# A change to a kernel

A Trainium2 kernel in raw Bass. Each change is traced through the code before it is run; then its result is given, and at the end why.

## The inputs

From the reference program:

~~~python
kernel_name = 'mk_cond_resid_d4_seqx_r2_d5ba03'
~~~

The reference program's inputs, by name, type and shape:

~~~text
x: float32 [32, 128, 512]
cond_256: float32 [32, 128]
mask_SxS_bk1: bool [128, 128]
L0_cond_Wqkv: float32 [1536, 512]
L0_cond_bqkv: float32 [1536]
L0_cond_Wout: float32 [512, 512]
L0_cond_bout: float32 [512]
L0_cond_Wc1: float32 [512, 640]
L0_cond_bc1: float32 [512]
L0_cond_Wc2: float32 [16, 512]
L0_cond_bc2: float32 [16]
L0_cond_We1: float32 [512, 128]
L0_cond_be1: float32 [512]
L0_cond_We2: float32 [512, 512]
L0_cond_be2: float32 [512]
L0_cond_ln_g: float32 [512]
L0_cond_ln_b: float32 [512]
L1_cond_Wq: float32 [512, 512]
L1_cond_Wk: float32 [512, 512]
L1_cond_Wv: float32 [512, 512]
L1_cond_Wo: float32 [512, 512]
L1_cond_rms_scale: float32 [512]
L1_cond_Wc: float32 [1024, 128]
L1_cond_bc: float32 [1024]
L2_cond_Wq: float32 [512, 512]
L2_cond_Wk: float32 [512, 512]
L2_cond_Wv: float32 [512, 512]
L2_cond_Wo: float32 [512, 512]
L2_cond_g1w: float32 [512, 128]
L2_cond_g1b: float32 [512]
L2_cond_b1w: float32 [512, 128]
L2_cond_b1b: float32 [512]
L2_cond_g2w: float32 [512, 128]
L2_cond_g2b: float32 [512]
L2_cond_b2w: float32 [512, 128]
L2_cond_b2b: float32 [512]
L2_cond_gate_w: float32 [2048, 512]
L2_cond_hid_w: float32 [2048, 512]
L2_cond_out_w: float32 [512, 2048]
L3_cond_q_right: float32 [4, 128]
L3_cond_spectral_gate: float32 [1, 1, 1, 128]
~~~

## The kernel

This version passes the check below. Parts that the changes do not touch are left out, as marked.

~~~python
from contextlib import ExitStack
import numpy as np
import concourse.bass as bass
from concourse import mybir
ALU = mybir.AluOpType
ACT = mybir.ActivationFunctionType
F32 = mybir.dt.float32
F32R = mybir.dt.float32r
F16 = mybir.dt.float16
BF16 = mybir.dt.bfloat16
AX_X = mybir.AxisListType.X
P = 128
B = 32
E = 512
CH = E // P
# ... lines 16 to 18 left out
T = 256
NB = T // P
G = B // NB
# ... lines 22 to 24 left out
FT = 512
# ... lines 26 to 38 left out
def positive(value):
    return not (isinstance(value, int) and value <= 0)
# ... lines 41 to 48 left out
class Splitter:
    def __init__(self, nc, hold, tag, loads, stage, stage_of=None):
        self.nc, self.loads, self.stage = nc, loads, stage
        self.stage_of = [n % len(stage) for n in range(len(loads))] if stage_of is None else stage_of
        self.before = [[m for m in range(n) if self.stage_of[m] == self.stage_of[n]] for n in range(len(loads))]
        self.loaded = [held(nc, hold, f"{tag}_w_loaded{n}") for n in range(len(stage))]
        self.high_done = held(nc, hold, f"{tag}_w_high")
        self.low_done = held(nc, hold, f"{tag}_w_low")
    def tile(self, n):
        return self.stage[self.stage_of[n]][:, 0:self.loads[n][0].shape[1]]
    def load(self, sp, n):
        if self.before[n]:
            sp.wait_ge(self.low_done, self.before[n][-1] + 1)
        sp.dma_start(self.tile(n), self.loads[n][0]).then_inc(self.loaded[self.stage_of[n]], 16)
# ... lines 63 to 65 left out
    def low(self, dve, n):
        _, high, low = self.loads[n]
        dve.wait_ge(self.high_done, n + 1)
        self.nc.vector.tensor_tensor(low, self.tile(n), f32(high), ALU.subtract).then_inc(self.low_done, 1)
def flat3(t):
    return t[:].rearrange("p c e -> p (c e)")
def prepare(nc, hold, k, a, weights):
    with ExitStack() as ctx:
        def sb(name, shape, dt=F32):
            return ctx.enter_context(nc.sbuf_tensor("prep_" + name, shape, dt))
        def sem(name):
            return held(nc, hold, "prep_" + name)
# ... lines 78 to 104 left out
        ps = [ctx.enter_context(nc.psum_tensor(f"prep_ps{n}", [P, 512], F32)) for n in range(8)]
        ws = Splitter(nc, hold, "prep", weights, [sb(f"stage{n}", [P, CH * E]) for n in range(2)])
        small_loaded, e2_loaded, late_loaded = sem("small_loaded"), sem("e2_loaded"), sem("late_loaded")
        cond_done, fp_done, gb_done, turn_done, logits_done, c_done, field_done = (
            sem(n) for n in ("cond_done", "fp_done", "gb_done", "turn_done", "logits_done", "c_done", "field_done"))
        exp_done, relu_done, root_done, deviation_done, soft_done = (sem(n) for n in ("exp_done", "relu_done", "root_done", "deviation_done", "soft_done"))
        silu_done, squares_done, variance_done, fp_normed, fp_turned, logits_shifted, field_scaled = (
            sem(n) for n in ("silu_done", "squares_done", "variance_done", "fp_normed", "fp_turned", "logits_shifted", "field_scaled"))
        dve_step = sem("dve_step")
# ... lines 114 to 118 left out
        def _(sp):
            for dst, src in small:
                sp.dma_start(dst, src).then_inc(small_loaded, 16)
            sp.dma_start(w_e2[:], a["w_e2"]).then_inc(e2_loaded, 16)
            for dst, src in late:
                sp.dma_start(dst, src).then_inc(late_loaded, 16)
            for n in range(len(weights)):
                ws.load(sp, n)
# ... lines 127 to 163 left out
        def _(act):
# ... lines 165 to 167 left out
            for c in range(CH):
                last = nc.scalar.activation(relu1[:, c, :], ps[1][:, c * B:(c + 1) * B], ACT.Relu, bias=col["be1"][:, c:c + 1])
            last.then_inc(relu_done, 1)
# ... lines 171 to 176 left out
            for n in range(len(weights)):
                ws.high(act, n)
        @block.vector
        def _(dve):
# ... lines 181 to 219 left out
            for i in range(4):
                for j in range(4):
                    nc.vector.tensor_scalar(lm[:, 4 * i + j:4 * i + j + 1], lq[:, il[i][j]:il[i][j] + 1], float(sl[i][j]), None, ALU.mult)
                    last = nc.vector.tensor_scalar(rm[:, 4 * i + j:4 * i + j + 1], rq[:, il[i][j]:il[i][j] + 1], float(sr[i][j]), None, ALU.mult)
            done(last)
# ... lines 225 to 247 left out
            for m in range(4):
                for i in range(4):
                    row = k["mix"][:, 4 * i:4 * i + 4]
                    if m == 0:
                        last = nc.vector.tensor_scalar(row, rm[:, 0:4], lm[:, 4 * i:4 * i + 1], None, ALU.mult)
                    else:
                        last = nc.vector.scalar_tensor_tensor(out=row, in0=rm[:, 4 * m:4 * m + 4], scalar=lm[:, 4 * i + m:4 * i + m + 1],
                                                              in1=row, op0=ALU.mult, op1=ALU.add)
                done(last)
# ... lines 257 to 264 left out
            for c in range(CH):
                o = (CH + c) * B
                last = nc.vector.tensor_scalar(sc1[:, c, :], ps[3][:, o:o + B], col["bc"][:, CH + c:CH + c + 1], 1.0, ALU.add, ALU.add)
            done(last)
# ... lines 269 to 272 left out
            for n in range(len(weights)):
                ws.low(dve, n)
def attention(nc, hold, k, x_in, x_out, wh, wl, a):
    ALL = 3 * G
    with ExitStack() as ctx:
        def sb(name, shape, dt=F32):
            return ctx.enter_context(nc.sbuf_tensor(f"att_{name}", shape, dt))
        def sem(name):
            return held(nc, hold, f"att_{name}")
# ... lines 282 to 285 left out
        xres = sb("xres", [P, CH, T])
# ... lines 287 to 299 left out
        th, tl = sb("th", [P, CH, T], F32R), sb("tl", [P, CH, T], F32R)
        tb = sb("tb", [P, CH, NB])
        fd = sb("fd", [P, NB])
        cz, ce, cc, c8, cf = (sb(n, [P, NB * H]) for n in ("cz", "ce", "cc", "c8", "cf"))
        spare = sb("spare", [P, CH // 2 * E])
        gt, bt = ([sb(f"{n}{m}", [P, CH, NB]) for m in range(2)] for n in ("gt", "bt"))
        eps = sb("eps", [P, 1])
        with ExitStack() as first_layer:
            wh["c"], wl["c"] = (first_layer.enter_context(nc.sbuf_tensor(f"att_wc{part}", [P, CH, E], F32R)) for part in "hl")
        af, sq = sb("af", [P, CH, T])[:], sb("sq", [P, CH, T])[:]
        half, quarter = sb("half", [P, 2, T])[:], sb("quarter", [P, T])[:]
        sd, rs = ([sb(f"{n}{m}", [P, T])[:] for m in range(2)] for n in ("sd", "rs"))
        halves = [slice(0, CH // 2), slice(CH // 2, CH)]
        FIRST, NEXT = 6, 8
        kinds = [(0, n) for n in "cvo"] + [(layer, n) for layer in (1, 2) for n in "kqvo"]
        loads = [(a[f"L{layer}_{n}"][:, m * CH // 2 * E:(m + 1) * CH // 2 * E], flat3(wh[n][:, part]), flat3(wl[n][:, part]))
                 for layer, n in kinds for m, part in enumerate(halves)]
        stage = [of[:].rearrange("p b e -> p (b e)"), shifted[:].rearrange("p n h j -> p (n h j)"), xres[:].rearrange("p c t -> p (c t)"),
# ... lines 318 to 329 stand in the diff
                    if i - G * layer in (-2, -1, 0):
                        return layer, i - G * layer
            return None
        def swaps(i, s, table):
            at = swap(i)
            return [load_at(at[0], kind, m) for kind, m in table[at[1]].get(s, [])] if at else []
        bank_a = [bank("bank_a0"), bank("bank_a1")]
        bank_s = [bank("bank_s0"), bank("bank_s1")]
        bank_t = [bank("bank_t0"), bank("bank_t1")]
# ... lines 339 to 345 stand in the diff
        v_first, v_rest, v_second, v_split = sem("v_first"), sem("v_rest"), sem("v_second"), sem("v_split")
        t_high, t_split, tb_ready = sem("t_high"), sem("t_split"), sem("tb_ready")
        coh_sum, coh_z, coh_e, coh_step, fd_ready = sem("coh_sum"), sem("coh_z"), sem("coh_e"), sem("coh_step"), sem("fd_ready")
        s_full, top_ready, shift_done, exp_done = sem("s_full"), sem("top_ready"), sem("shift_done"), sem("exp_done")
        t_full, p_high, p_low = sem("t_full"), sem("p_high"), sem("p_low")
        pv_done, rz_step, o_free = sem("pv_done"), sem("rz_step"), sem("o_free")
        b_full, b_free, ot_high = sem("b_full"), sem("b_free"), sem("ot_high")
        sq_ready, sum_step = sem("sq_ready"), sem("sum_step")
        norm_step, eps_set, y_ready = [sem("norm_step0"), sem("norm_step1")], sem("eps_set"), sem("y_ready")
        cur = [0]
        def lay(p):
            return p // G if isinstance(p, int) else cur[0]
        def local(p):
            return p - G * lay(p)
        def has(i, ahead):
            return not isinstance(i, int) or i + ahead < ALL
        def post(i):
            return has(i, 0) and not (isinstance(i, int) and i < 1) and lay(i - 1) == 1
        def pre(i):
            return has(i, 2) and lay(i + 2) == 2
        def fills_of(i):
            return [("o", 0), ("o", 1), ("k", 0), ("q", 0), ("k", 1), ("q", 1)] + ([("c", 0), ("c", 1)] if lay(i + 1) == 0 else []) + [("v", 0), ("v", 1)]
# ... lines 368 to 376 left out
        def a_turn(p, fill):
# ... lines 378 to 380 left out
            place = {"o": 0, "k": 1 + m, "q": 1 + m, "c": 3, "v": 4 if lay(p) == 0 else 3}[kind]
            if isinstance(j, int) and j < 0:
                return bk, place - 1
            if isinstance(j, int) and j == ALL:
                return bk, 4 * ALL + 15
            first = j < G if isinstance(j, int) else cur[0] == 0
# ... lines 387 to 394 left out
        def active(i, fill):
            if fill[0] == "o":
                return not (isinstance(i, int) and i < 1)
            return has(i, 1)
        def group_of(i, fill):
            return i - 1 if fill[0] == "o" else i + 1
        def b_order(i):
            if lay(i) == 0:
                return ["coh", "vsum0", "ot0", "vsum1", "ot1"]
            if post(i) and pre(i):
                return ["post", "ot0", "pre", "ot1"]
            return (["post"] if post(i) else []) + (["pre"] if pre(i) else []) + ["ot0", "ot1"]
        def b_turn(i, name):
            if not isinstance(i, int):
                return {0: 5 * i, 1: 3 * i + 31, 2: 3 * i + 34}[cur[0]] + b_order(i).index(name)
            return sum(len(b_order(n)) for n in range(i)) + b_order(i).index(name)
        def norm_turn(kind, n):
            if not isinstance(n, int):
# ... lines 413 to 418 stand in the diff
            return 2 * (4 * i + j) if lay(i) < 2 else 4 * i + j + 4 * 2 * G
        def value_slot(u):
            return min(u + 3, UNITS + 1)
        def iterate(eng, body):
            for layer in range(3):
                lo = G * layer
                body(lo)
                cur[0] = layer
                with eng.Fori(lo + 1, lo + G - 2) as i:
                    body(i)
                body(lo + G - 2)
                body(lo + G - 1)
        block = ctx.enter_context(nc.Block())
        @block.sync
        def _(sp):
            def move(dram, n, tile, out, done):
                d = dram[bass.ds(local(n), 1)].rearrange("g p c t -> (g p) c t")
                sp.dma_start(d if out else tile, tile if out else d).then_inc(done, 16)
            def load(n):
                if positive(n):
                    sp.wait_ge(x_split, n)
                move(x_in[lay(n)], n, xf[:], False, x_loaded)
            def store(n):
                if lay(n) == 1:
                    sp.wait_ge(y_ready, local(n) + 1)
# ... lines 444 to 450 stand in the diff
                    sp.wait_ge(s_full, UNITS * (p - 1) + 4 * (m + 1))
                    sp.sem_inc(stack_begun, 1)
                sp.wait_ge(a_free[a_turn(p, (kind, m))[0]], a_done(p, (kind, m)))
                sp.sem_inc(stack_begun, 1)
                for n, src in enumerate((high, high, low) if kind == "k" else (high, low, high)):
# ... lines 456 to 464 stand in the diff
                    load(1)
                ws.load(sp, n)
            for m in range(2):
                for kind in "kq":
                    stack(0, kind, m)
            sp.wait_ge(ws.low_done, FIRST)
            def body(i):
                if has(i, 2):
                    load(i + 2)
                if positive(i):
                    if post(i):
                        load_residual(i - 1)
                    else:
# ... lines 478 to 494 stand in the diff
        @block.tensor
        def _(pe):
            def mm3(out, w_h, w_l, x_h, x_l, first=True, last=True):
                nc.tensor.matmul(out, w_h, x_h, start=first, stop=False)
                nc.tensor.matmul(out, w_l, x_h, start=False, stop=False)
                return nc.tensor.matmul(out, w_h, x_l, start=False, stop=last)
            def project(p, fill, part):
                kind, m = fill
                bk, n = a_turn(p, fill)
                if part == 0:
                    if positive(n):
                        pe.wait_ge(a_free[bk], n)
                    if isinstance(p, int) and p % G == 0 and m == 0:
                        if p == 0 and kind in "cv":
                            pe.wait_ge(ws.low_done, 2 * "cv".index(kind) + 2)
                        if p > 0 and kind in "kqv":
                            pe.wait_ge(ws.low_done, load_at(lay(p), kind, 1) + 1)
# ... lines 512 to 515 left out
                if kind == "v":
                    for c in (2 * part, 2 * part + 1):
                        mm = mm3(bank_a[bk][:], xh[:, c, m * P:(m + 1) * P], xl[:, c, m * P:(m + 1) * P], wh["v"][:, c, :], wl["v"][:, c, :],
                                 first=(c == 0), last=(c == CH - 1))
                else:
                    o = 2 * m + part
                    x_h, x_l = (oth, otl) if kind == "o" else (xh, xl)
                    for c in range(CH):
                        mm = mm3(bank_a[bk][:, part * T:(part + 1) * T], wh[kind][:, c, o * P:(o + 1) * P], wl[kind][:, c, o * P:(o + 1) * P],
                                 x_h[:, c, :], x_l[:, c, :], first=(c == 0), last=(c == CH - 1))
                if part == 1:
                    mm.then_inc(a_full[bk], 1)
            def scores(i, u):
# ... lines 529 to 531 left out
                masked = lay(i) == 1
                if positive(n - 1):
# ... lines 534 to 543 left out
            def turn_probs(i, u):
                n = UNITS * i + u
                pe.wait_ge(exp_done, n + 1)
                if positive(n - 1):
# ... lines 548 to 551 left out
            def weigh_values(i, u):
# ... lines 553 to 556 left out
                if u % 2 == 0:
                    if positive(o_turn(i, u // 2)):
# ... lines 559 to 566 left out
            def coherence(i):
                if positive(b_turn(i, "coh")):
# ... lines 569 to 584 left out
            def turn_output(i, m):
                pe.wait_ge(b_free, b_turn(i, f"ot{m}"))
                if lay(i) != 0:
# ... lines 588 to 593 left out
            def norm_sum(i, kind, n):
                pe.wait_ge(b_free, b_turn(i, ("post", "pre")[kind]))
# ... lines 596 to 601 left out
            def body(i):
# ... lines 603 to 607 left out
                for s in range(SLOTS):
                    ahead = 1 if s >= UNITS else 0
                    if s == 5 and lay(i) == 0:
                        sum_values(i, 0)
                    if s == 6 and post(i):
                        norm_sum(i, 0, i - 1)
                    if s == (9 if post(i) else 6) and pre(i):
# ... lines 615 to 620 left out
                    if s == 9 and lay(i) == 0:
# ... lines 622 to 627 left out
                    if s == 0:
                        project_pieces(pieces[s])
                        ahead = len(pieces[s])
                        if lay(i) == 0:
# ... lines 632 to 638 left out
                if isinstance(i, int) and i == 0:
                    pe.wait_ge(ws.low_done, FIRST)
                if isinstance(i, int) and i in (G, 2 * G):
                    pe.wait_ge(ws.low_done, load_at(lay(i), "o", 1) + 1)
# ... lines 643 to 647 left out
        def _(act):
            def read_fill(p, fill):
                kind, m = fill
                bk, n = a_turn(p, fill)
                layer = lay(p)
# ... lines 653 to 655 left out
                if kind == "o":
                    if m == 0 and positive(local(p)):
                        act.wait_ge(y_ready, local(p))
                    nc.scalar.activation(af[:, 2 * m:2 * m + 2, :], bank_a[bk][:].rearrange("p (c t) -> p c t", c=2), ACT.Copy).then_inc(a_free[bk], 1)
                    if m == 1:
                        for b in range(2):
                            act.wait_ge(a_free[b], a_done(p, ("o", b)))
                        squares(norm_turn(0, p), af)
# ... lines 664 to 669 left out
                if kind == "c":
                    if positive(2 * p + m - 1):
# ... lines 672 to 674 left out
                    for c in range(2):
                        for b in range(NB):
                            last = nc.scalar.activation(tf[:, m, c, b * P:(b + 1) * P], src[:, c, b * P:(b + 1) * P], ACT.Tanh, bias=tb[:, 2 * m + c, b:b + 1])
                            if c == 1 and b == NB - 1:
                                last.then_inc(a_free[bk], 1)
                    if m == 0 and positive(p):
# ... lines 681 to 685 left out
                if positive(STACKED * p):
                    act.wait_ge(stacked[m], STACKED * p)
                if layer == 0:
                    cols = k["bk"] if kind == "k" else k["bq"]
                    for c in range(2):
                        last = nc.scalar.activation(dst[:, 2 * m + c, :], src[:, c, :], ACT.Identity, bias=cols[:, 2 * m + c:2 * m + c + 1])
                else:
                    last = nc.scalar.activation(dst[:, 2 * m:2 * m + 2, :], src, ACT.Copy)
                last.then_inc(k_high if kind == "k" else q_high, 1)
            def high_probs(i, u):
                n = UNITS * i + u
                act.wait_ge(t_full, n + 1)
                if positive(n - 1):
# ... lines 699 to 704 left out
            def high_output(i, m):
                act.wait_ge(b_full, b_turn(i, f"ot{m}") + 1)
                if m == 0:
                    if positive(i):
                        act.wait_ge(a_full[1], a_done(i - 1, ("o", 1)))
                nc.scalar.activation(oth[:, 2 * m:2 * m + 2, :], bank_b[:].rearrange("p (c t) -> p c t", c=2), ACT.Copy).then_inc(ot_high, 1)
            def squares(turn, src):
                if positive(2 * turn):
                    act.wait_ge(sum_step, 2 * turn)
                nc.scalar.activation(sq, src, ACT.Square).then_inc(sq_ready, 1)
            def deviation(i, kind, n):
                act.wait_ge(b_full, b_turn(i, ("post", "pre")[kind]) + 1)
                if positive(2 * local(n)):
                    act.wait_ge(norm_step[kind], 2 * local(n))
                nc.scalar.activation(sd[kind], bank_b[:, 0:T], ACT.Sqrt, bias=eps[:, 0:1], scale=1.0 / E).then_inc(b_free, 1)
            def first_values(p, b):
                if b == 0:
                    if positive(UNITS * p):
                        act.wait_ge(pv_done, UNITS * p)
                    if positive(p) and lay(p - 1) == 0:
# ... lines 725 to 730 left out
            def high_x(n):
                if lay(n) == 2:
# ... lines 733 to 735 left out
                if positive(n):
                    act.wait_ge(a_full[1], a_done(n - 1, ("v", 1)))
                nc.scalar.activation(xh[:], xf[:], ACT.Copy).then_inc(x_high, 1)
            def new_weights(i, s):
                for n in swaps(i, s, HIGH_AT):
                    layer, kind = kinds[n // 2]
                    if n % 2 == 0:
                        act.wait_ge(a_full[a_turn(0, (kind, 1))[0]], a_done(G * layer - 1, (kind, 1)))
                    ws.high(act, n)
                for n in swaps(i, s, LOAD_AT):
                    if ws.stage_of[n] == VR:
                        act.wait_ge(v_split, NB * (i + 1))
                    if ws.stage_of[n] == TF and not [m for m in ws.before[n] if m >= FIRST]:
                        act.wait_ge(t_split, 2 * G)
                    ws.load(act, n)
            act.wait_ge(eps_set, 1)
            high_x(0)
            for s, pieces in enumerate(pieces_of(-1)):
                if s < FIRST and s % 2 == 0:
                    for n in (s, s + 1):
                        ws.high(act, n)
# ... lines 757 to 762 left out
            def body(i):
                pieces = pieces_of(i)
                for s in range(SLOTS):
# ... lines 766 to 772 left out
                    if s == 1 and lay(i) == 0:
                        act.wait_ge(coh_z, i + 1)
                        if positive(5 * i):
# ... lines 776 to 786 left out
                    if s == 6 and post(i):
                        deviation(i, 0, i - 1)
                    if s == (6 if post(i) else 3) and pre(i):
                        act.wait_ge(x_loaded, 16 * (i + 3))
                        squares(norm_turn(1, i + 2), xf[:])
                    if s == (9 if post(i) else 6) and pre(i):
                        deviation(i, 1, i + 2)
                    new_weights(i, s)
                    if s == 10 and has(i, 1):
                        first_values(i + 1, 0)
                if has(i, 1):
                    first_values(i + 1, 1)
                new_weights(i, SLOTS)
                if has(i, 2):
                    high_x(i + 2)
            iterate(act, body)
        @block.vector
        def _(dve):
            def read_fill(p, fill):
                kind, m = fill
                bk, n = a_turn(p, fill)
                layer = lay(p)
                if kind == "c":
                    return
                src = bank_a[bk][:].rearrange("p (c t) -> p c t", c=2)
# ... lines 812 to 818 stand in the diff
                            o = 2 * m + c
                            last = nc.vector.scalar_tensor_tensor(out=xres[:, o, :], in0=src[:, c, :], scalar=k["bout"][:, o:o + 1],
                                                                  in1=xres[:, o, :], op0=ALU.add, op1=ALU.add)
                    else:
                        part = xres[:, 2 * m:2 * m + 2, :]
                        last = nc.vector.tensor_tensor(part, src, part, ALU.add)
                    last.then_inc(a_free[bk], 1)
                    return
                if kind == "v":
                    if layer == 0:
                        dve.wait_ge(a_full[bk], n + 1)
                        if positive(p):
                            dve.wait_ge(v_split, NB * (p - 1) + m + 1)
                        nc.vector.tensor_tensor(vf[:, m, :], bank_a[bk][:], k["bv"][:], ALU.add).then_inc(a_free[bk], 1)
                    return
                high, low = (kh, kl) if kind == "k" else (qh, ql)
                dve.wait_ge(k_high if kind == "k" else q_high, 2 * p + m + 1)
                if layer == 0:
                    cols = k["bk"] if kind == "k" else k["bq"]
                    for c in range(2):
                        o = 2 * m + c
                        last = nc.vector.scalar_tensor_tensor(out=low[:, o, :], in0=src[:, c, :], scalar=cols[:, o:o + 1], in1=f32(high[:, o, :]),
                                                              op0=ALU.add, op1=ALU.subtract)
                else:
                    last = nc.vector.tensor_tensor(low[:, 2 * m:2 * m + 2, :], src, f32(high[:, 2 * m:2 * m + 2, :]), ALU.subtract)
                last.then_inc(a_free[bk], 1)
            def shift_scores(i, u):
# ... lines 846 to 850 left out
                if positive(n - 1):
# ... lines 852 to 856 left out
            def normalise(i, j):
# ... lines 858 to 862 left out
                if lay(i) == 0:
# ... lines 864 to 866 left out
                if lay(i) == 1:
                    nc.vector.tensor_scalar(r, r, k["any_key"][:, 0:1], None, ALU.mult).then_inc(rz_step, 1)
                if lay(i) != 2:
                    dve.wait_ge(rz_step, z_turn(i, j) + 2)
                if j % 2 == 0:
                    if positive(i):
# ... lines 873 to 876 left out
            def add_field(i, m):
# ... lines 878 to 880 left out
                for b in range(NB):
                    part = of[:, b, m * 256:(m + 1) * 256]
                    last = nc.vector.scalar_tensor_tensor(out=part, in0=bank_b[:, b * 256:(b + 1) * 256], scalar=fd[:, b:b + 1], in1=part, op0=ALU.mult, op1=ALU.add)
                last.then_inc(b_free, 1)
# ... lines 885 to 893 left out
            def norm_gains(kind, n):
                if positive(local(n)):
                    dve.wait_ge((y_ready, x_normed)[kind], local(n))
                gains, biases = ((k["gain"], k["shift"]), (k["g1"], k["b1"]))[kind]
                nc.vector.tensor_copy(gt[kind][:], gains[:, :, bass.ds(NB * local(n), NB)])
                nc.vector.tensor_copy(bt[kind][:], biases[:, :, bass.ds(NB * local(n), NB)])
            def norm_start(i, kind, n):
                dve.wait_ge(b_free, b_turn(i, ("post", "pre")[kind]) + 1)
                nc.vector.reciprocal(rs[kind], sd[kind]).then_inc(norm_step[kind], 1)
            def norm_scale(kind, n):
                tile = (af, xf[:])[kind]
                dve.wait_ge(norm_step[kind], 2 * local(n) + 1)
                nc.vector.tensor_tensor(tile, tile, bcast_mid(rs[kind], CH), ALU.mult).then_inc(norm_step[kind], 1)
            def norm_end(n, m):
                if m == 0:
                    dve.wait_ge(norm_step[1], 2 * local(n) + 2)
                for c in (2 * m, 2 * m + 1):
                    for b in range(NB):
                        part = xf[:, c, b * P:(b + 1) * P]
                        last = nc.vector.tensor_scalar(part, part, gt[1][:, c, b:b + 1], bt[1][:, c, b:b + 1], ALU.mult, ALU.add)
                if m == 1:
                    last.then_inc(x_normed, 1)
            def norm_add(n, m):
                if m == 0:
                    dve.wait_ge(norm_step[0], 2 * local(n) + 2)
                    dve.wait_ge(res_ready, local(n) + 1)
# ... lines 920 to 926 stand in the diff
            def low_x(n):
                dve.wait_ge(x_high, n + 1)
                nc.vector.tensor_tensor(xl[:], xf[:], f32(xh[:]), ALU.subtract).then_inc(x_split, 1)
            nc.vector.memset(eps[:], 1e-6).then_inc(eps_set, 1)
            low_x(0)
            nc.vector.tensor_copy(tb[:], k["tanh_bias"][:, :, 0:NB]).then_inc(tb_ready, 1)
            for s, pieces in enumerate(pieces_of(-1)):
                if s < FIRST and s % 2 == 0:
                    for n in (s, s + 1):
                        ws.low(dve, n)
                for fill, part in pieces:
                    if part == 1 and active(-1, fill):
                        read_fill(0, fill)
            def body(i):
                pieces = pieces_of(i)
                for s in range(SLOTS):
                    if s < UNITS:
                        shift_scores(i, s)
# ... lines 945 to 951 left out
                    if s == 9 and post(i):
                        norm_scale(0, i - 1)
                    if s == 9 and pre(i) and not post(i):
                        norm_scale(1, i + 2)
                    if s in (4, 6, 8, 9):
                        normalise(i, (4, 6, 8, 9).index(s))
                    if s == 1 and has(i, 1) and lay(i + 1) == 1:
# ... lines 959 to 961 left out
                    if s == 0 and lay(i) == 0:
                        dve.wait_ge(b_full, b_turn(i, "coh") + 1)
                        nc.vector.tensor_copy(fd[:], k["field"][:, bass.ds(NB * i, NB)]).then_inc(fd_ready, 1)
                        if positive(i):
# ... lines 966 to 973 left out
                    if s == 3 and lay(i) == 0:
# ... lines 975 to 977 left out
                        nc.vector.reciprocal(cc[:], ce[:]).then_inc(coh_step, 1)
                        dve.wait_ge(coh_step, 5 * i + 2)
                        nc.vector.tensor_scalar_add(c8[:], cc[:], 1e-8).then_inc(coh_step, 1)
                        dve.wait_ge(coh_step, 5 * i + 3)
                        nc.vector.reciprocal(c8[:], c8[:]).then_inc(coh_step, 1)
                        dve.wait_ge(coh_step, 5 * i + 4)
                        nc.vector.scalar_tensor_tensor(out=cf[:], in0=cc[:], scalar=1.0 - FIELD, in1=c8[:], op0=ALU.mult, op1=ALU.mult).then_inc(coh_step, 1)
                    if s == 6 and lay(i) == 0:
                        add_field(i, 0)
                    if s == 9 and lay(i) == 0:
                        add_field(i, 1)
                    if s == 4 and post(i):
                        norm_gains(0, i - 1)
                        add_squares(norm_turn(0, i - 1))
                    if s == 7 and post(i):
                        norm_start(i, 0, i - 1)
                    if s == (7 if post(i) else 4) and pre(i):
                        norm_gains(1, i + 2)
# ... lines 996 to 1010 stand in the diff
                        nc.vector.tensor_copy(tb[:], k["tanh_bias"][:, :, bass.ds(NB * (i + 1), NB)]).then_inc(tb_ready, 1)
                    for n in swaps(i, s, LOW_AT):
                        ws.low(dve, n)
            iterate(dve, body)
            for m in range(2):
                read_fill(ALL - 1, ("o", m))
        @block.gpsimd
        def _(pool):
            def low_x(n):
                pool.wait_ge(x_high, n + 1)
                nc.gpsimd.tensor_tensor(xl[:], xf[:], f32(xh[:]), ALU.subtract).then_inc(x_split, 1)
            def parts(t, b):
                return t[:, b].rearrange("p (h d) -> p h d", h=H)
            def rest_of_values(p, b):
                pool.wait_ge(v_first, NB * p + b + 1)
                nc.gpsimd.tensor_tensor(parts(vr, b), parts(vf, b), v1[:, b, :, 0:HD], ALU.subtract).then_inc(v_rest, 1)
            def third_values(p, b):
                pool.wait_ge(v_second, NB * p + b + 1)
                nc.gpsimd.tensor_tensor(v3[:, b, :, 0:HD], parts(vr, b), v2[:, b, :, 0:HD], ALU.subtract).then_inc(v_split, 1)
            def low_t(p):
                for m in range(2):
                    pool.wait_ge(t_high, 2 * p + m + 1)
# ... lines 1033 to 1040 stand in the diff
            for b in range(NB):
                rest_of_values(0, b)
            low_x(1)
            def body(i):
                for b in range(NB):
                    third_values(i, b)
                if post(i):
                    shift_residual(i - 1)
                if has(i, 1):
                    if lay(i + 1) == 0:
                        low_t(i + 1)
                    if swap(i) == (1, -2):
                        pool.wait_ge(ws.low_done, load_at(1, "k", 1) + 1)
                    for b in range(NB):
                        rest_of_values(i + 1, b)
                if has(i, 2) and lay(i + 2) != 1:
                    low_x(i + 2)
            iterate(pool, body)
def gated_mlp(nc, hold, k, x_in, layer_in, partial, x_out, w_gate, w_hid, w_out):
    tag = "mlp"
    groups = SWEEPS * FG
    with ExitStack() as ctx:
        def sb(name, shape, dt=F32):
            return ctx.enter_context(nc.sbuf_tensor(f"{tag}_{name}", shape, dt))
        def sem(name):
            return held(nc, hold, f"{tag}_{name}")
# ... lines 1067 to 1084 left out
        ws = Splitter(nc, hold, tag, loads, [sb(f"stage{n}", [P, 2 * E]) for n in range(2)] +
# ... lines 1086 to 1088 left out
        gt, bt = sb("gt", [P, CH, FT // P]), sb("bt", [P, CH, FT // P])
# ... lines 1090 to 1095 left out
        x_loaded, res_loaded, stored = sem("x_loaded"), sem("res_loaded"), sem("stored")
        layer_loaded, res_added = sem("layer_loaded"), sem("res_added")
        sq_ready, sum_step, sd_ready, norm_step, h_high, h_low = (sem(n) for n in ("sq_ready", "sum_step", "sd_ready", "norm_step", "h_high", "h_low"))
        turn_full, silu_done, prod_done, a_high, a_low, down_done = (sem(n) for n in ("turn_full", "silu_done", "prod_done", "a_high", "a_low", "down_done"))
        y_read, mix_step, eps_set, h_ready = sem("y_read"), sem("mix_step"), sem("eps_set"), sem("h_ready")
        row_begun = sem("row_begun")
# ... lines 1102 to 1109 left out
        def has(j, ahead):
            return not isinstance(j, int) or 0 <= j + ahead < groups
        def second(j):
            return j >= FG if isinstance(j, int) else in_second[0]
        def index(j):
            return j % FG if isinstance(j, int) else j - FG if in_second[0] else j
        def wait_bank_free(eng, j, at):
            back = at - 2
            if back < 0:
                if isinstance(j, int) and j == 0:
                    if back == -1:
                        eng.wait_ge(sd_ready, 1)
                    return
                j, back = j - 1, back + TURNS
            if has(j, 1) and back == NORM_AT:
                eng.wait_ge(sd_ready, j + 2)
            else:
                eng.wait_ge(prod_done, HC * j + (back - 1 if has(j, 1) and back > NORM_AT else back) + 1)
        in_second = [False]
        def iterate(eng, body):
            for sweep in range(SWEEPS):
# ... lines 1131 to 1134 left out
                with eng.Fori(begin + 2, begin + FG - 2, 2) as j:
# ... lines 1136 to 1139 left out
        def replaced(j, c):
            if not isinstance(j, int) or j not in (FG - 1, FG):
# ... lines 1142 to 1148 left out
        def _(sp):
            def move(n, dram, tile, out, done):
                for g in range(FT // T):
                    d = dram[bass.ds((FT // T) * n + g, 1)].rearrange("g p c t -> (g p) c t")
                    t = tile[:, :, g * T:(g + 1) * T]
                    sp.dma_start(d if out else t, t if out else d).then_inc(done, 16)
            move(0, x_in, xf, False, x_loaded)
            for n in range(6):
                ws.load(sp, n)
            def body(j, odd):
                if has(j, 1):
                    sp.wait_ge(h_low, CH * (j + 1))
                    move(index(j + 1), x_in, xf, False, x_loaded)
                if isinstance(j, int) and j == FG:
                    ws.load(sp, 2 * per_sweep - 2)
                if positive(j):
                    sp.wait_ge(y_read, CH * j)
                    if not second(j) or (isinstance(j, int) and j == FG):
                        move(index(j - 1), partial, res, True, stored)
                        sp.wait_ge(stored, 32 * j)
                if second(j):
                    move(index(j), partial, res, False, res_loaded)
                else:
                    move(j, x_in, res, False, res_loaded)
                    move(j, layer_in, yt, False, layer_loaded)
                if isinstance(j, int) and j == 0:
                    for n in range(6, per_sweep):
                        ws.load(sp, n)
                if isinstance(j, int) and j == FG - 1:
                    for n in range(per_sweep, 2 * per_sweep - 2):
                        ws.load(sp, n)
                if isinstance(j, int) and j == FG:
                    ws.load(sp, 2 * per_sweep - 1)
                elif second(j):
                    sp.wait_ge(mix_step, 4 * CH * (j - FG))
                    move(index(j - 1), x_out, ot, True, stored)
            iterate(sp, body)
            for i in range(CH):
                sp.wait_ge(mix_step, 4 * CH * (FG - 1) + 3 * (i + 1))
                for g in range(FT // T):
                    sp.dma_start(x_out[G - FT // T + g, :, i, :], ot[:, i, g * T:(g + 1) * T]).then_inc(stored, 16)
            sp.wait_ge(stored, 32 * (groups - 1) + 32 * CH)
        @block.tensor
        def _(pe):
            def mm3(out, w, x_h, x_l, first, last):
                nc.tensor.matmul(out, w[0], x_h, start=first, stop=False)
                nc.tensor.matmul(out, w[1], x_h, start=False, stop=False)
                return nc.tensor.matmul(out, w[0], x_l, start=False, stop=last)
# ... lines 1197 to 1200 left out
            def down(j, c):
                pe.wait_ge(a_low, HC * j + c + 1)
                if isinstance(j, int) and j in (0, FG):
                    pe.wait_ge(ws.low_done, (per_sweep if j else 0) + 3 * (c // 2) + 3)
                if c == 0:
                    if positive(CH * j):
# ... lines 1207 to 1210 left out
            def body(j, odd):
                at_once = isinstance(j, int) and j == 0
                if not at_once:
                    pe.wait_ge(h_low, CH * (j + 1))
                for c in range(HC):
# ... lines 1216 to 1220 left out
                    if isinstance(j, int) and j in (0, FG):
                        pe.wait_ge(ws.low_done, (per_sweep if j else 0) + 3 * (c // 2) + (1 if at_once and c == 0 else 2))
                    for w, bk in ((wg, bank_g[b]), (wu, bank_u[b])):
                        for e in range(CH):
                            if at_once and c == 0 and w is wg:
                                pe.wait_ge(h_low, e + 1)
                            if at_once and c == 0 and w is wu and e == 0:
                                pe.wait_ge(ws.low_done, 2)
# ... lines 1229 to 1232 left out
                    elif positive(j):
# ... lines 1234 to 1237 left out
        def _(act):
            def squares(n):
                act.wait_ge(x_loaded, 32 * (n + 1))
                if positive(2 * n):
# ... lines 1242 to 1244 left out
            def deviation(n, b, count):
                act.wait_ge(turn_full, count)
                if positive((1 + CH) * n):
                    act.wait_ge(norm_step, (1 + CH) * n)
                nc.scalar.activation(sd[:], bank_g[b][:], ACT.Sqrt, bias=eps[:, 0:1], scale=1.0 / E).then_inc(sd_ready, 1)
            def high_h(n, e, odd):
                act.wait_ge(h_ready, CH * n + e + 1)
                if e == 0 and not (isinstance(n, int) and n < 2):
# ... lines 1253 to 1257 left out
            for n in range(2):
                ws.high(act, n)
            for e in range(CH):
                high_h(0, e, 0)
            ws.high(act, 2)
            def body(j, odd):
                first = isinstance(j, int) and j == 0
                for c in range(HC):
                    if first and c % 2 == 0 and c + 2 < HC:
                        for n in range(3):
                            ws.high(act, 3 * (c // 2 + 1) + n)
                    n = HC * j + c
                    act.wait_ge(turn_full, turn(j, pos(j, c)) + 1)
                    if positive(n - 1):
# ... lines 1272 to 1276 left out
                    if positive(n - 1):
                        act.wait_ge(down_done, n - 1)
                    nc.scalar.activation(ah[:, c % 2, :], act_t[:, c % 2, :], ACT.Copy).then_inc(a_high, 1)
                    for m in replaced(j, c):
# ... lines 1281 to 1285 left out
                        ws.high(act, m)
# ... lines 1287 to 1291 left out
            act.wait_ge(stored, 32 * (groups - 1))
# ... lines 1293 to 1296 left out
        def _(dve):
            def norm_start(n):
                dve.wait_ge(sd_ready, n + 1)
                nc.vector.tensor_copy(gt[:], k["g2"][:, :, bass.ds((FT // P) * index(n), FT // P)])
                nc.vector.tensor_copy(bt[:], k["b2"][:, :, bass.ds((FT // P) * index(n), FT // P)])
                nc.vector.reciprocal(rs[:], sd[:]).then_inc(norm_step, 1)
            def norm(n, e):
# ... lines 1304 to 1306 left out
                for b in range(FT // P):
                    part = xf[:, e, b * P:(b + 1) * P]
                    last = nc.vector.tensor_scalar(part, part, gt[:, e, b:b + 1], bt[:, e, b:b + 1], ALU.mult, ALU.add)
                last.then_inc(h_ready, 1)
# ... lines 1311 to 1318 left out
            def mix_row(n, i):
                at = 4 * CH * (n - FG) + 4 * i
                if i == 0:
                    dve.wait_ge(stored, 32 * n)
# ... lines 1323 to 1327 left out
            def read_sums(j, sweep):
# ... lines 1329 to 1331 left out
                else:
                    dve.wait_ge(res_loaded, 32 * (j + 1))
# ... lines 1334 to 1340 left out
            for e in range(CH):
                norm(0, e)
                if e == 0:
                    ws.low(dve, 0)
            for n in range(1, 3):
                ws.low(dve, n)
            def body(j, odd):
                first = isinstance(j, int) and j == 0
                for c in range(HC):
                    n = HC * j + c
                    if first and c % 2 == 0 and c + 2 < HC:
                        for m in range(3):
                            ws.low(dve, 3 * (c // 2 + 1) + m)
# ... lines 1354 to 1356 left out
                    if positive(n - 1):
                        dve.wait_ge(a_low, n - 1)
                    nc.vector.tensor_tensor(act_t[:, c % 2, :], bank_u[par(odd, pos(j, c))][:], sg[:, c % 2, :], ALU.mult).then_inc(prod_done, 1)
                    mixes = second(j) and not (isinstance(j, int) and j == FG)
                    if c == 0 and positive(j):
# ... lines 1362 to 1364 left out
                    for m in replaced(j, c):
                        ws.low(dve, m)
# ... lines 1367 to 1384 left out
        def _(pool):
# ... lines 1386 to 1388 left out
            def body(j, odd):
                for c in range(HC):
                    n = HC * j + c
                    if c == 5 and not second(j):
                        pool.wait_ge(res_loaded, 32 * (j + 1))
# ... lines 1394 to 1398 left out
def build(nc, a, out):
    scratch = [nc.dram_tensor(f"resid{n}", (G, P, CH, T), F32, kind="Internal").ap() for n in range(4)]
# ... lines 1401 to 1437 left out
def kernel(**inputs):
# ... lines 1439 to 1452 left out
    arrays["x"] = g["x"].reshape(G, T, CH, P).transpose(0, 3, 2, 1)
# ... lines 1454 to 1488 left out
    out = nc.dram_tensor("out", (G, P, CH, T), F32, kind="ExternalOutput").ap()
# ... lines 1490 to 1493 left out
~~~

## The check

Each version is built for the chip and then run in the instruction-level simulator with its race detector on. The run must end, and the outputs must be finite and agree with the reference within bounds. A version can fail by a data race, a semaphore race, a deadlock, NaN or inf, wrong values, a read of memory that it has not written, or a refusal by the build. The simulator fills memory that was never written with NaN and refuses most reads of bytes that still belong to an earlier tile. The race detector takes semaphore waits and drains, with what follows from them, as order. Queue order serves between TensorE's matmuls and transposes, except in the row-tile case below; on another engine it does not order a compute instruction's write after an earlier compute instruction's read, whatever the distance. It also counts as data races, when nothing orders them, two engines on one PSUM bank and 32-partition quadrant, reads included; two matmuls from different row tiles of one tiling mode into one bank and quadrant; and two Pool instructions in which different Q7 cores both read or both write the same 16 partitions, the cores being counted from each operand's start partition. A wait on an engine's compute instruction covers its earlier compute instructions. Most reads of SBUF or PSUM bytes last written under another tensor's name are refused, padding included.

## Change 1, to the kernel above

~~~diff
--- before.py
+++ after.py
@@ -318,12 +318,12 @@
                  vr[:].rearrange("p b e -> p (b e)"), spare[:], tf[:].rearrange("p m c t -> p (m c t)")]
         VR, SPARE, TF = 3, 4, 5
         ws = Splitter(nc, hold, "att", loads, stage,
-                      [0, 1, 2, 3, 0, 1] + [SPARE, VR] + [SPARE, TF] * 7)
+                      [0, 1, 2, 3, 0, 1] + [SPARE, VR] + [SPARE, TF] * 6 + [TF, TF])
         def load_at(layer, kind, m):
             return FIRST + NEXT * (layer - 1) + 2 * "kqvo".index(kind) + m
-        LOAD_AT = {-2: {0: [("k", 0)], 2: [("k", 1)], 9: [("q", 0)], 12: [("q", 1)]}, -1: {1: [("v", 0)], 2: [("v", 1)], 7: [("o", 0)], 8: [("o", 1)]}, 0: {}}
-        HIGH_AT = {-2: {7: [("k", 0)], 8: [("k", 1)], 11: [("q", 0)]}, -1: {0: [("q", 1)], 4: [("v", 0)], 5: [("v", 1)]}, 0: {4: [("o", 0)], 5: [("o", 1)]}}
-        LOW_AT = {-2: {7: [("k", 0)], 8: [("k", 1)], 11: [("q", 0)]}, -1: {1: [("q", 1)], 4: [("v", 0)], 5: [("v", 1)]}, 0: {4: [("o", 0)], 5: [("o", 1)]}}
+        LOAD_AT = {-2: {0: [("k", 0)], 2: [("k", 1)], 9: [("q", 0)], 12: [("q", 1)]}, -1: {1: [("v", 0)], 2: [("v", 1)], 7: [("o", 0)]}, 0: {4: [("o", 1)]}}
+        HIGH_AT = {-2: {7: [("k", 0)], 8: [("k", 1)], 11: [("q", 0)]}, -1: {0: [("q", 1)], 4: [("v", 0)], 5: [("v", 1)]}, 0: {3: [("o", 0)], 7: [("o", 1)]}}
+        LOW_AT = {-2: {7: [("k", 0)], 8: [("k", 1)], 11: [("q", 0)]}, -1: {1: [("q", 1)], 4: [("v", 0)], 5: [("v", 1)]}, 0: {3: [("o", 0)], 7: [("o", 1)]}}
         def swap(i):
             if isinstance(i, int):
                 for layer in (1, 2):
@@ -339,7 +339,7 @@
         bank_o = bank("bank_o")
         bank_b = bank("bank_b")
         x_loaded, x_high, x_split, x_normed = sem("x_loaded"), sem("x_high"), sem("x_split"), sem("x_normed")
-        res_loaded, res_ready, stored = sem("res_loaded"), sem("res_ready"), sem("stored")
+        res_loaded, spare_loaded, res_ready, stored = sem("res_loaded"), sem("spare_loaded"), sem("res_ready"), sem("stored")
         a_full, a_free = [sem("a_full0"), sem("a_full1")], [sem("a_free0"), sem("a_free1")]
         k_high, q_high = sem("k_high"), sem("q_high")
         stacked, stack_begun = [sem("stacked0"), sem("stacked1")], sem("stack_begun")
@@ -413,6 +413,13 @@
                 return n - 17 + 1 if kind == 0 else n - 16
             turns = [(m, i) for i in range(ALL) for m, yes in ((0, post(i)), (1, pre(i))) if yes]
             return turns.index((0, n + 1) if kind == 0 else (1, n - 2))
+        def residual(n):
+            return spare[:].rearrange("p (c t) -> p c t", c=CH) if isinstance(n, int) and n == 2 * G - 1 else xres[:]
+        def wait_residual(eng, n):
+            if isinstance(n, int) and n == 2 * G - 1:
+                eng.wait_ge(spare_loaded, 16)
+            else:
+                eng.wait_ge(res_loaded, 16 * (n + 1 if lay(n) < 2 else n))
         def o_turn(i, j):
             return 4 * i + j
         def z_turn(i, j):
@@ -444,7 +451,7 @@
                 else:
                     for m in range(2):
                         sp.wait_ge(a_free[m], a_done(n, ("o", m)))
-                move(x_out[lay(n)], n, xres[:], True, stored)
+                move(x_out[lay(n)], n, residual(n), True, stored)
             def stack(p, kind, m):
                 dst, high, low = (ks, kh, kl) if kind == "k" else (qs, qh, ql)
                 if kind == "k" and positive(UNITS * (p - 1) + 4 * (m + 1)):
@@ -456,9 +463,12 @@
                     for h in range(4):
                         sp.dma_start(f32(dst[HD * n:HD * (n + 1), m, h]), f32(src[HD * h:HD * (h + 1), 2 * m:2 * m + 2])).then_inc(stacked[m], 16)
             def load_residual(i):
-                if positive(16 * i):
-                    sp.wait_ge(stored, 16 * i)
-                move(x_in[lay(i)], i, xres[:], False, res_loaded)
+                others = isinstance(i, int) and i in (2 * G - 1, 2 * G)
+                if positive(16 * (i - others)):
+                    sp.wait_ge(stored, 16 * (i - others))
+                if isinstance(i, int) and i == 2 * G - 1:
+                    sp.wait_ge(ws.low_done, load_at(2, "v", 0) + 1)
+                move(x_in[lay(i)], i, residual(i), False, spare_loaded if isinstance(i, int) and i == 2 * G - 1 else res_loaded)
             load(0)
             for n in range(FIRST):
                 if n == 4:
@@ -478,17 +488,17 @@
                         store(i - 1)
                 if has(i, 1):
                     stack(i + 1, "k", 0)
-                if lay(i) != 1 and not post(i):
+                if lay(i) != 1:
                     load_residual(i)
                 if has(i, 1):
                     stack(i + 1, "q", 0)
                     stack(i + 1, "k", 1)
-                if post(i):
+                if post(i) and not pre(i):
                     store(i - 1)
                 if has(i, 1):
                     stack(i + 1, "q", 1)
-                if lay(i) != 1 and post(i):
-                    load_residual(i)
+                if post(i) and pre(i):
+                    store(i - 1)
             iterate(sp, body)
             store(ALL - 1)
             sp.wait_ge(stored, 16 * ALL)
@@ -812,7 +822,7 @@
                 if kind == "o":
                     if layer == 1:
                         return
-                    dve.wait_ge(res_loaded, 16 * (p + 1))
+                    wait_residual(dve, p)
                     dve.wait_ge(a_full[bk], n + 1)
                     if layer == 0:
                         for c in range(2):
@@ -920,7 +930,7 @@
                 for c in (2 * m, 2 * m + 1):
                     for b in range(NB):
                         o = slice(b * P, (b + 1) * P)
-                        last = nc.vector.scalar_tensor_tensor(out=xres[:, c, o], in0=af[:, c, o], scalar=gt[0][:, c, b:b + 1], in1=xres[:, c, o],
+                        last = nc.vector.scalar_tensor_tensor(out=residual(n)[:, c, o], in0=af[:, c, o], scalar=gt[0][:, c, b:b + 1], in1=residual(n)[:, c, o],
                                                               op0=ALU.mult, op1=ALU.add)
                 if m == 1:
                     last.then_inc(y_ready, 1)
@@ -996,15 +1006,16 @@
                         add_squares(norm_turn(1, i + 2))
                     if s == (9 if post(i) else 7) and pre(i):
                         norm_start(i, 1, i + 2)
-                    if s >= 10 and post(i):
+                    if s >= 10 and post(i) and not pre(i):
                         norm_add(i - 1, s - 10)
-                    if s == 10 and pre(i) and post(i):
-                        norm_scale(1, i + 2)
                     if s >= 10 and pre(i) and not post(i):
                         norm_end(i + 2, s - 10)
                     if s == 11 and pre(i) and post(i):
+                        norm_scale(1, i + 2)
                         for m in range(2):
                             norm_end(i + 2, m)
+                        for m in range(2):
+                            norm_add(i - 1, m)
                     if s == 7 and has(i, 1) and lay(i + 1) == 0:
                         dve.wait_ge(a_free[0], a_done(i, ("c", 0)))
                         dve.wait_ge(a_free[1], a_done(i, ("c", 1)))
@@ -1033,8 +1044,8 @@
                     nc.gpsimd.tensor_tensor(tl[:, 2 * m:2 * m + 2, :], tf[:, m], f32(th[:, 2 * m:2 * m + 2, :]), ALU.subtract).then_inc(t_split, 1)
             def shift_residual(n):
                 pool.wait_ge(sum_step, 2 * (norm_turn(0, n) + 1))
-                pool.wait_ge(res_loaded, 16 * (n + 1))
-                x4 = xres[:].rearrange("p c (b t) -> p c b t", b=NB)
+                wait_residual(pool, n)
+                x4 = residual(n).rearrange("p c (b t) -> p c b t", b=NB)
                 nc.gpsimd.tensor_tensor(x4, x4, bt[0][:].unsqueeze(3).broadcast_to([P, CH, NB, P]), ALU.add).then_inc(res_ready, 1)
             low_t(0)
             pool.wait_ge(ws.low_done, FIRST)
~~~

### Trace

1. The hunks in order.
- Stage map: loads 20 and 21 both go to TF. L*_o m=1 now loads at swap offset 0 slot 4. High and low of o0 move to slot 3 and of o1 to slot 7.
- New semaphore `spare_loaded`.
- New helpers: `residual(n)` gives `spare` for n=31 and `xres` otherwise; `wait_residual` picks the semaphore.
- `store` moves from `residual(n)`.
- `load_residual` alters the `stored` count for 31 and 32, adds a `low_done` wait for 31, and picks tile and semaphore.
- SP body: `load_residual(i)` comes early for every layer other than 1; the store for post-and-pre groups follows the last stack.
- DVE: `wait_residual`, `norm_add` on `residual(n)`, and for post-and-pre groups the order in slot 11 is scale, `norm_end`, `norm_add`.
- Pool: `shift_residual` uses the two helpers.

2. Constants. NB=2, G=16, ALL=48. `loads` holds 11 kinds × 2 = 22 entries, and the new list has 6+2+12+2 = 22. Even entries 8 to 18 are SPARE, odd entries 9 to 19 are TF, and 20 and 21 are TF. `post` holds for i=17..32 and `pre` for i from 30, so both hold for exactly 30, 31 and 32. Fori bodies hand over non-integers, and `lay` then gives `cur[0]`, so loop bodies never meet both.

3. Do the weight loads overwrite a tile in use? Layer 2: load 20 is issued by ACT at i=31 slot 7. Its last predecessor in TF is 19, so the wait is `low_done` ≥ 20, which DVE reaches in slot 5 of body 31. Load 21, at i=32 slot 4, waits `low_done` ≥ 21, met by `low(20)` in slot 3. Layer 1: load 12 (SPARE, i=15) waits 11. Load 13 (TF, i=16 slot 4) has predecessors 9 and 11 and waits 12. Load 14 (SPARE, i=30) waits 13 and load 15 waits 14. `low` waits for `high_done`, so each count covers both readers. The first attention use of TF still has the `t_split` wait of 2G, and `tf` serves only layer 0. The tile is free each time.

4. Can the new slots deadlock? At i=32 ACT runs `high(20)` at the end of slot 3, waiting for `a_full` of ("o",1) of group 31. Then slot 4 blocks in `load(21)` until DVE has done `low(20)`, which needs only `high_done` 21. ACT has by then finished slot 3, so DVE is not waiting for a later ACT slot through this edge. The table behind `pieces_of` is left out. DVE's `add_squares` in slot 4 needs the squares that ACT issues after reading ("o",1); this suggests that the o pieces end by slot 3, without proving it. PE waits for 14 and 22 only after its slot loop, and slot 7 supplies both. No printed line makes a cycle.

5. Is old `wh["o"]` still being read when it is overwritten? `high(20)` carries the wait `a_done(G * layer - 1, (kind, 1))` for an even n. `high(21)` follows on the same engine, and both lows follow their highs. PE reads the new o weights in body 33, after the 22. That order holds.

6. Who owns `spare` before residual 31? Shape first: CH//2·E = 1024 columns and CH·T = 1024, both float32, so the rearranged view is exact. The last weight there is 18, since `load_at(2,"v",0)` = 6+8+4 = 18. SP waits `low_done` ≥ 19 before the DMA, which covers the weight DMA's data, ACT's high and DVE's low. Load 20 no longer lands there. DVE reaches 19 in body 31 and SP needs it in body 32. The bytes belong to `spare` under that name throughout.

7. `xres` around the switch. Body 31: `load_residual(30)` waits `stored` ≥ 480, and `store(30)` comes last, after y_ready ≥ 15. Body 32: `load_residual(31)` has `others` true, waits 480 and goes to `spare`. `load_residual(32)` waits 16·31 = 496, which needs stores 0 to 30 in full; `store(31)` has not been issued, so nothing else can fill the count. This protects `xres` from the read by `store(30)`. `store(31)` then reads `spare`. Body 33: `store(32)`, then `load_residual(33)` waits 528, which needs all 33 stores, so having 31 and 32 in flight together is harmless. The final wait is still 16·48.

8. Load counts. `res_loaded` receives loads 0 to 30 (496), then 32 (512), up to 47 (752). `wait_residual` for layer 2 asks 16·n: 512 for n=32 and 752 for 47. For n=30 it asks 496. For n=31 it asks `spare_loaded` ≥ 16, one DMA with its full 16. The Trainium skill's DMA page warns that two transfers in flight on one semaphore can mix their increments; 31 and 32 use separate ones. In the layer 2 loop n = i-1 starts at 32 with `cur[0]` = 2. The counts agree.

9. SP progress with late stores. In bodies 30 to 32, stack q1 waits for `a_free` of the q1 fill and then y_ready, which DVE raises in slot 11. Does DVE in slot 11 need SP beyond the stacks? `norm_add` needs `res_ready`, from Pool, which needs the residual load, and SP issues that at the body's start. ACT's read of o for group 31 needs y_ready ≥ 15, raised in body 31. No wait points forward.

10. DVE order in slot 11. `norm_start(1)` is in slot 9. `norm_scale` waits norm_step[1] ≥ 2·local+1, `norm_end` waits +2, and `norm_add` waits norm_step[0] ≥ 2·local+2 and `res_ready`. Scale 0 was in slot 9. Is `gt[0]` rewritten before `norm_add` reads it? The next `norm_gains(0)` waits y_ready ≥ local(n), so no. `bt[0]` is likewise held by y_ready behind `res_ready`. rs[1] is rewritten only after a deviation that waits for norm_step[1]. ACT's `high_x(i+2)` stands at the body's end and x_normed comes earlier than y_ready, so the delay blocks nothing.

11. Pool in body 32: `shift_residual(31)` waits `sum_step` and `spare_loaded`, then adds in place on SBUF, which is legal for Pool. DVE waits for `res_ready` ≥ 16 and writes the same tile. SP stores after y_ready ≥ 16. All three agree on `residual(31)`.

12. DRAM: store 31 writes x_out[1] local 15. Readers of that row come at load(47) in body 45, after the 528 wait in body 33. The row is complete by then.

13. Build: `i - others` with a Fori index subtracts the bool False, an int in Python; no printed rule rejects it. One more semaphore is small against the 256 on the core, of which some are reserved.

14. No fault was found. The riskiest new access is the DMA of residual 31 into `spare`, closed by `sp.wait_ge(ws.low_done, load_at(2, "v", 0) + 1)`; next is residual 32 into `xres` ahead of `store(31)`, closed by the 496 wait. What remains open is the hidden piece table for slot 3 and the bool in the index arithmetic. The forecast is a pass.

Verdict before the run: it passes the check (chance of passing: 84 in 100).

### Result

The version passed the check. It also gave the right result on a Trainium2 chip.

## Why change 1 passed

A near version failed with a semaphore race:

~~~text
SemaphoreRace: SP (I-1043) increments semaphore 112:att_res_loaded from 512 to 528 and is not ordered after Pool (I-10645)'s wait for it >= 512, which can be met by SP (I-1025) (incremented it to 512) and also by this update: on hardware the wait may pass after either.
~~~

From that version to this one:

~~~diff
--- before.py
+++ after.py
@@ -340,5 +340,5 @@
         bank_b = bank("bank_b")
         x_loaded, x_high, x_split, x_normed = sem("x_loaded"), sem("x_high"), sem("x_split"), sem("x_normed")
-        res_loaded, res_ready, stored = sem("res_loaded"), sem("res_ready"), sem("stored")
+        res_loaded, spare_loaded, res_ready, stored = sem("res_loaded"), sem("spare_loaded"), sem("res_ready"), sem("stored")
         a_full, a_free = [sem("a_full0"), sem("a_full1")], [sem("a_free0"), sem("a_free1")]
         k_high, q_high = sem("k_high"), sem("q_high")
@@ -416,4 +416,9 @@
         def residual(n):
             return spare[:].rearrange("p (c t) -> p c t", c=CH) if isinstance(n, int) and n == 2 * G - 1 else xres[:]
+        def wait_residual(eng, n):
+            if isinstance(n, int) and n == 2 * G - 1:
+                eng.wait_ge(spare_loaded, 16)
+            else:
+                eng.wait_ge(res_loaded, 16 * (n + 1 if lay(n) < 2 else n))
         def o_turn(i, j):
             return 4 * i + j
@@ -464,5 +469,5 @@
                 if isinstance(i, int) and i == 2 * G - 1:
                     sp.wait_ge(ws.low_done, load_at(2, "v", 0) + 1)
-                move(x_in[lay(i)], i, residual(i), False, res_loaded)
+                move(x_in[lay(i)], i, residual(i), False, spare_loaded if isinstance(i, int) and i == 2 * G - 1 else res_loaded)
             load(0)
             for n in range(FIRST):
@@ -818,5 +823,5 @@
                     if layer == 1:
                         return
-                    dve.wait_ge(res_loaded, 16 * (p + 1))
+                    wait_residual(dve, p)
                     dve.wait_ge(a_full[bk], n + 1)
                     if layer == 0:
@@ -1040,5 +1045,5 @@
             def shift_residual(n):
                 pool.wait_ge(sum_step, 2 * (norm_turn(0, n) + 1))
-                pool.wait_ge(res_loaded, 16 * (n + 1))
+                wait_residual(pool, n)
                 x4 = residual(n).rearrange("p c (b t) -> p c b t", b=NB)
                 nc.gpsimd.tensor_tensor(x4, x4, bt[0][:].unsqueeze(3).broadcast_to([P, CH, NB, P]), ALU.add).then_inc(res_ready, 1)
~~~

The easiest place to break is SP's body 32. `load_residual(31)` and `load_residual(32)` are issued there before `store(31)`. The second waits only for `stored` >= 16·31 = 496, which is stores 0 to 30, so load 32 need not wait for Pool to see load 31.

In the near version both loads raised `res_loaded`: 31 from 496 to 512 and 32 from 512 to 528. Pool's `shift_residual(31)` waited for 16·32 = 512. The message names that wait, the update to 512 and the unordered update to 528.

The passing version gives load 31 `spare_loaded`, and `wait_residual` asks it for 16. `res_loaded` then skips 31: load 30 ends at 496, load 32 at 512 and load 47 at 752, hence `16 * (n + 1 if lay(n) < 2 else n)`. The update to 512 follows every wait for 496, since it needs `store(30)`, which follows `y_ready`, `res_ready` and Pool's wait.

The message points to the rule: an increment that could also meet a wait, and that the wait did not count, must be ordered after the wait or after the increments that it counted. The DMA page supports it for the chip: two DMAs in flight on one semaphore can fill a wait before the first has landed. The near version on a chip: not run.

The trace in hindsight. Step 8 decides it: it recounts `res_loaded` as 496, 512 and 752, gives 31 its own semaphore and names the danger of mixed increments. Steps 6 and 7 close the tile reuse with `low_done` >= 19 and `stored` >= 480 and 496; those recount correctly. Step 14 ranks the `spare` write first, although the near version broke at the shared semaphore.

Step 4 rested on the left-out piece table and an inference about slot 3; step 12 took the tie between `x_out[1]` and the layer 2 input from unprinted lines. The pass settles the deadlock doubt and the bool in `i - others`.

To carry over. When a change lets a second DMA be issued before the first is known to have landed and before its consumer has passed its wait, check whether both raise one semaphore; if one load moves to its own semaphore, recount every later threshold on the old one.
